# First version of the fused decoder layer: five hand-synchronised engine streams, software-pipelined over 32 batch elements

A Trainium2 kernel in raw Bass, reviewed for correctness before it was run.

## The reference

~~~python
import numpy as np
import jax
import jax.numpy as jnp
def _softmax(x, axis=-1):
    return jax.nn.softmax(x, axis=axis)
def _gelu(x):
    return jax.nn.gelu(x, approximate=True)
def _silu(x):
    return jax.nn.silu(x)
def _sigmoid(x):
    return jax.nn.sigmoid(x)
def _layernorm(x, axis=-1, eps=1e-05):
    m = jnp.mean(x, axis=axis, keepdims=True)
    v = jnp.var(x, axis=axis, keepdims=True)
    return (x - m) / jnp.sqrt(v + eps)
def _scatter_add(tgt, idx, src, axis=0):
    return tgt.at[idx].add(src)
def _segment_sum(src, seg, n):
    return jax.ops.segment_sum(src, seg, n)
kernel_name = 'mk_decoder_preln_d1_seqx_r4_48fa4e'
def setup_inputs(seed: int=0):
    np.random.seed(seed)
    _w = jnp.asarray
    def _rec_inputs():
        import jax
        import jax.numpy as jnp
        _rk = jax.random.key(seed)
        x = -0.0002928 + 1 * jax.random.normal(jax.random.fold_in(_rk, 1), (32, 256, 256), jnp.float32)
        _lenS = 256 - jax.random.randint(jax.random.fold_in(_rk, 7), (32,), 0, max(1, 256 // 4) + 1, jnp.int32)
        _lenS2 = 256 - jax.random.randint(jax.random.fold_in(_rk, 8), (32,), 0, max(1, 256 // 4) + 1, jnp.int32)
        _ctx_1024P = jax.random.normal(jax.random.fold_in(_rk, 11), (32, 16, 256), jnp.float32)
        _ctx_1024c = jax.random.dirichlet(jax.random.fold_in(_rk, 511), 0.3 * jnp.ones((16,), jnp.float32), (32, 256))
        _ctx_1024t = jnp.einsum('bsk,bkd->bsd', _ctx_1024c, _ctx_1024P)
        _ctx_1024t = _ctx_1024t * jax.lax.rsqrt(jnp.mean(jnp.square(_ctx_1024t)) + 1e-12) * 0.953939
        ctx_1024 = -1.39393e-06 + 0.999914 * (_ctx_1024t + 0.3 * jax.random.normal(jax.random.fold_in(_rk, 611), (32, 256, 256), jnp.float32))
        _validS = jnp.arange(256)[None, :] < _lenS[:, None]
        _validS2 = jnp.arange(256)[None, :] < _lenS2[:, None]
        _causal = jnp.tril(jnp.ones((256, 256), dtype=bool))
        mask_BxS_ik0 = jnp.where(jnp.broadcast_to(_validS[:, :], (32, 256)), 0, 1).astype(jnp.int32)
        return (x, ctx_1024, mask_BxS_ik0)
    x, ctx_1024, mask_BxS_ik0 = _rec_inputs()
    def _L0_attn_setup():
        import jax, jax.numpy as jnp
        import numpy as np
        HEAD_DIM = 64
        N_HEADS = 16
        BASE = 10000.0
        SCALES = (1.0, 4.0, 16.0)
        def _avg_cos_sin(T, head_dim, base, scales):
            pos = jnp.arange(T, dtype=jnp.float32)
            i = jnp.arange(head_dim // 2, dtype=jnp.float32)
            coss, sins = ([], [])
            for s in scales:
                freqs = 1.0 / (base * s) ** (2.0 * i / head_dim)
                ang = pos[:, None] * freqs[None, :]
                coss.append(jnp.cos(ang))
                sins.append(jnp.sin(ang))
            return (jnp.mean(jnp.stack(coss), 0), jnp.mean(jnp.stack(sins), 0))
        def _rope(x, cos, sin):
            xe = x[..., 0::2]
            xo = x[..., 1::2]
            re = xe * cos - xo * sin
            ro = xe * sin + xo * cos
            return jnp.stack([re, ro], axis=-1).reshape(x.shape)
        key = jax.random.key(seed)
        ks = jax.random.split(key, 5)
        B, T, D = (2, 512, 256)
        s = 1.0 / np.sqrt(D)
        return {'x': jax.random.normal(ks[0], (B, T, D), dtype=jnp.float32), 'Wq': jax.random.normal(ks[1], (D, N_HEADS * HEAD_DIM), dtype=jnp.float32) * s, 'Wk': jax.random.normal(ks[2], (D, N_HEADS * HEAD_DIM), dtype=jnp.float32) * s, 'Wv': jax.random.normal(ks[3], (D, N_HEADS * HEAD_DIM), dtype=jnp.float32) * s, 'Wo': jax.random.normal(ks[4], (N_HEADS * HEAD_DIM, D), dtype=jnp.float32) * s}
    _L0_attn_all = _L0_attn_setup()
    _L0_attn_in = {k: v for k, v in _L0_attn_all.items() if k in ('Wq', 'Wk', 'Wv', 'Wo')}
    del _L0_attn_all
    def _L0_xattn_setup():
        import jax, jax.numpy as jnp
        import numpy as np
        HEADS = 16
        DIM_HEAD = 64
        SCALE = DIM_HEAD ** (-0.5)
        MASK_NEG = 1000000.0
        def _split_heads(t):
            b, n, _ = t.shape
            return t.reshape(b, n, HEADS, DIM_HEAD).transpose(0, 2, 1, 3)
        key = jax.random.key(seed)
        ks = jax.random.split(key, 6)
        B, N, M, D = (2, 512, 512, 256)
        inner = HEADS * DIM_HEAD
        x = jax.random.normal(ks[0], (B, N, D), dtype=jnp.float32)
        context = jax.random.normal(ks[1], (B, M, D), dtype=jnp.float32)
        mask = jax.random.randint(ks[2], (B, N), 0, 2, dtype=jnp.int32)
        Wq = jax.random.normal(ks[3], (D, inner), dtype=jnp.float32) * D ** (-0.5)
        Wkv = jax.random.normal(ks[4], (D, 2 * inner), dtype=jnp.float32) * D ** (-0.5)
        Wout = jax.random.normal(ks[5], (inner, D), dtype=jnp.float32) * inner ** (-0.5)
        bout = jnp.zeros((D,), dtype=jnp.float32)
        return {'x': x, 'context': context, 'mask': mask, 'Wq': Wq, 'Wkv': Wkv, 'Wout': Wout, 'bout': bout}
    _L0_xattn_all = _L0_xattn_setup()
    _L0_xattn_in = {k: v for k, v in _L0_xattn_all.items() if k in ('Wq', 'Wkv', 'Wout', 'bout')}
    del _L0_xattn_all
    def _L0_ffn_setup():
        import jax, jax.numpy as jnp
        import numpy as np
        TOP_K = 2
        key = jax.random.key(seed)
        k1, k2, k3 = jax.random.split(key, 3)
        B, S, H, E = (4, 512, 256, 8)
        hidden_states = jax.random.normal(k1, (B, S, H), dtype=jnp.float32)
        Wg = jax.random.normal(k2, (H, E), dtype=jnp.float32) * H ** (-0.5)
        We = jax.random.normal(k3, (E, H, H), dtype=jnp.float32) * H ** (-0.5)
        be = jnp.zeros((E, H), dtype=jnp.float32)
        return {'hidden_states': hidden_states, 'Wg': Wg, 'We': We, 'be': be}
    _L0_ffn_all = _L0_ffn_setup()
    _L0_ffn_in = {k: v for k, v in _L0_ffn_all.items() if k in ('Wg', 'We', 'be')}
    del _L0_ffn_all
    return {'x': x, 'ctx_1024': ctx_1024, 'mask_BxS_ik0': mask_BxS_ik0, 'L0_attn_Wq': _L0_attn_in['Wq'], 'L0_attn_Wk': _L0_attn_in['Wk'], 'L0_attn_Wv': _L0_attn_in['Wv'], 'L0_attn_Wo': _L0_attn_in['Wo'], 'L0_xattn_Wq': _L0_xattn_in['Wq'], 'L0_xattn_Wkv': _L0_xattn_in['Wkv'], 'L0_xattn_Wout': _L0_xattn_in['Wout'], 'L0_xattn_bout': _L0_xattn_in['bout'], 'L0_ffn_Wg': _L0_ffn_in['Wg'], 'L0_ffn_We': _L0_ffn_in['We'], 'L0_ffn_be': _L0_ffn_in['be']}
def reference(x, ctx_1024, mask_BxS_ik0, L0_attn_Wq, L0_attn_Wk, L0_attn_Wv, L0_attn_Wo, L0_xattn_Wq, L0_xattn_Wkv, L0_xattn_Wout, L0_xattn_bout, L0_ffn_Wg, L0_ffn_We, L0_ffn_be):
    import jax
    import jax.numpy as jnp
    def _L0_attn_ref(x, Wq, Wk, Wv, Wo):
        import jax, jax.numpy as jnp
        import numpy as np
        HEAD_DIM = 64
        N_HEADS = 16
        BASE = 10000.0
        SCALES = (1.0, 4.0, 16.0)
        def _avg_cos_sin(T, head_dim, base, scales):
            pos = jnp.arange(T, dtype=jnp.float32)
            i = jnp.arange(head_dim // 2, dtype=jnp.float32)
            coss, sins = ([], [])
            for s in scales:
                freqs = 1.0 / (base * s) ** (2.0 * i / head_dim)
                ang = pos[:, None] * freqs[None, :]
                coss.append(jnp.cos(ang))
                sins.append(jnp.sin(ang))
            return (jnp.mean(jnp.stack(coss), 0), jnp.mean(jnp.stack(sins), 0))
        def _rope(x, cos, sin):
            xe = x[..., 0::2]
            xo = x[..., 1::2]
            re = xe * cos - xo * sin
            ro = xe * sin + xo * cos
            return jnp.stack([re, ro], axis=-1).reshape(x.shape)
        B, T, D = x.shape
        H, hd = (N_HEADS, HEAD_DIM)
        q = (x @ Wq).reshape(B, T, H, hd).transpose(0, 2, 1, 3)
        k = (x @ Wk).reshape(B, T, H, hd).transpose(0, 2, 1, 3)
        v = (x @ Wv).reshape(B, T, H, hd).transpose(0, 2, 1, 3)
        cos, sin = _avg_cos_sin(T, hd, BASE, SCALES)
        q = _rope(q, cos, sin)
        k = _rope(k, cos, sin)
        scale = 1.0 / np.sqrt(hd).astype(np.float32)
        attn = jax.nn.softmax(jnp.einsum('bhqd,bhkd->bhqk', q, k) * scale, axis=-1)
        out = jnp.einsum('bhqk,bhkd->bhqd', attn, v)
        out = out.transpose(0, 2, 1, 3).reshape(B, T, H * hd)
        return out @ Wo
    def _L0_xattn_ref(x, context, mask, Wq, Wkv, Wout, bout):
        import jax, jax.numpy as jnp
        import numpy as np
        HEADS = 16
        DIM_HEAD = 64
        SCALE = DIM_HEAD ** (-0.5)
        MASK_NEG = 1000000.0
        def _split_heads(t):
            b, n, _ = t.shape
            return t.reshape(b, n, HEADS, DIM_HEAD).transpose(0, 2, 1, 3)
        kv = context @ Wkv
        k, v = jnp.split(kv, 2, axis=-1)
        q = x @ Wq
        q, k, v = (_split_heads(q), _split_heads(k), _split_heads(v))
        dots = jnp.einsum('bhnd,bhmd->bhnm', q, k) * SCALE
        dots = dots - (1.0 - mask.astype(jnp.float32))[:, None, :, None] * MASK_NEG
        attn = jax.nn.softmax(dots, axis=-1)
        out = jnp.einsum('bhnm,bhmd->bhnd', attn, v)
        b, h, n, d = out.shape
        out = out.transpose(0, 2, 1, 3).reshape(b, n, h * d)
        return out @ Wout + bout
    def _L0_ffn_ref(hidden_states, Wg, We, be):
        import jax, jax.numpy as jnp
        import numpy as np
        TOP_K = 2
        B, S, H = hidden_states.shape
        T = B * S
        x = hidden_states.reshape(T, H)
        probs = jax.nn.softmax(x @ Wg, axis=-1)
        top_vals, top_idx = jax.lax.top_k(probs, TOP_K)
        gates = top_vals / jnp.sum(top_vals, axis=-1, keepdims=True)
        expert_out = jnp.einsum('th,ehd->etd', x, We) + be[:, None, :]
        tok = jnp.arange(T)[:, None]
        sel = expert_out[top_idx, tok, :]
        out = jnp.sum(gates[..., None] * sel, axis=1)
        return out.reshape(B, S, H)
    x = x + _L0_attn_ref(_layernorm(x, axis=-1), L0_attn_Wq, L0_attn_Wk, L0_attn_Wv, L0_attn_Wo)
    x = x + _L0_xattn_ref(_layernorm(x, axis=-1), ctx_1024, mask_BxS_ik0, L0_xattn_Wq, L0_xattn_Wkv, L0_xattn_Wout, L0_xattn_bout)
    x = x + _L0_ffn_ref(_layernorm(x, axis=-1), L0_ffn_Wg, L0_ffn_We, L0_ffn_be)
    return x
_drawn_inputs = setup_inputs
def setup_inputs(seed=0):
    import zlib
    import numpy as np
    out = dict(_drawn_inputs(seed))
    spreads = {'L0_xattn_bout': (0.0, 0.1), 'L0_ffn_be': (0.0, 0.1)}
    factors = {}
    for name, (base, spread) in spreads.items():
        noise = np.random.default_rng([zlib.crc32(name.encode()), seed]).standard_normal(out[name].shape)
        drawn = base * np.exp(spread * noise) if base else spread * noise
        out[name] = jnp.asarray(drawn.astype(out[name].dtype))
    for name, factor in factors.items():
        out[name] = (out[name] * factor).astype(out[name].dtype)
    return out
~~~

## The kernel

A first version; none has passed the check yet.

The kernel runs the whole pre-norm decoder layer (rotary self-attention, masked cross-attention, top-2 mixture of experts) with the weights resident in SBUF, split into float32r high and low parts so that three matmul passes stay close to fp32. Each batch element takes 36 slots. Its head pipeline is interleaved with projection, normalisation, router and expert units of the same, next and previous element. Counting semaphores with a fixed number of increments per element order the engines. Unrolled bodies at -1, 0, 31 and 32 fill and drain the pipeline around one dynamic loop.

~~~python
from contextlib import ExitStack
import numpy as np
import concourse.bass as bass
from concourse import mybir
F32 = mybir.dt.float32
F32R = mybir.dt.float32r
I32 = mybir.dt.int32
U32 = mybir.dt.uint32
ALU = mybir.AluOpType
ACT = mybir.ActivationFunctionType
AX = mybir.AxisListType
B, T, D = 32, 256, 256
H, HD = 16, 64
E = 8
P = 128
NT = T // P
NC = D // P
HG = 4
GW = HG * HD
NG = H // HG
NH = 2 * H
HALF = HD // 2
SCALE = HD ** -0.5
MASK_NEG = 1000000.0
EPS = 1e-5
SLOTS = 36
DRAIN = (16, 20)
P_BUFS = 3
STATS = 4
def head_in(s):
    off, s = divmod(s, SLOTS)
    if DRAIN[0] <= s < DRAIN[1]:
        return None
    return off, (s if s < DRAIN[0] else s - (DRAIN[1] - DRAIN[0])), s
UNITS = {s: [] for s in range(SLOTS)}
for _g, _s, _o in ((1, 0, 0), (2, 4, 0), (3, 8, 0), (0, 32, 1)):
    UNITS[_s] += [("QP", _g, _o)]
    UNITS[_s + 1] += [("QT", _g, _o), ("KP", _g, _o)]
    UNITS[_s + 2] += [("V", _g, _o)]
    UNITS[_s + 3] += [("KT", _g, _o)]
for _s, _u in ((4, ("L3", 0, -1)), (6, ("LG", 0, -1)), (8, ("GT", 0, -1)), (10, ("BI", 0, -1)),
               (10, ("CT", 0, 0)), (12, ("EX", 0, -1)), (12, ("KT", 4, 0)), (13, ("EX", 1, -1)),
               (14, ("V", 4, 0)), (14, ("EX", 2, -1)), (15, ("EX", 3, -1)), (16, ("EX", 4, -1)),
               (16, ("KT", 5, 0)), (17, ("EX", 5, -1)), (18, ("EX", 6, -1)), (19, ("EX", 7, -1)),
               (19, ("L2", 0, 0)), (19, ("V", 5, 0)), (19, ("QT", 4, 0)), (19, ("QT", 5, 0)),
               (24, ("KT", 6, 0)), (25, ("QT", 6, 0)), (26, ("V", 6, 0)),
               (28, ("KT", 7, 0)), (29, ("QT", 7, 0)), (30, ("V", 7, 0)), (30, ("L1", 0, 1))):
    UNITS[_s] += [_u]
FLAT = [u for s in range(SLOTS) for u in UNITS[s]]
def layer(nc, x_d, ctx_d, mask_d, sq_d, sk_d, sv_d, so_d, cq_d, ckv_d, co_d, bout_d, wg_d, we_d,
          be_d, cos_d, sin_d, iota_d, out_d):
    ctx = ExitStack()
    with ctx:
        def sb(name, shape, dt=F32):
            return ctx.enter_context(nc.sbuf_tensor(name, shape, dt))
        class Count:
            def __init__(self, name, per, step=1):
                self.sem = ctx.enter_context(nc.semaphore(name))
                self.per, self.step = per, step
            def up(self, instruction):
                instruction.then_inc(self.sem, self.step)
            def wait(self, engine, b, off, k):
                value = b * (self.per * self.step) + (off * self.per + k) * self.step
                if not (isinstance(b, int) and value <= 0):
                    engine.wait_ge(self.sem, value)
        w_hi = sb("w_hi", [P, 8, NC * H * HD], F32R)
        w_lo = sb("w_lo", [P, 8, NC * H * HD], F32R)
        we_hi = sb("we_hi", [P, NC, E * D], F32R)
        we_lo = sb("we_lo", [P, NC, E * D], F32R)
        wg_f = sb("wg_f", [P, NC, E])
        wg_hi = sb("wg_hi", [P, NC, E], F32R)
        wg_lo = sb("wg_lo", [P, NC, E], F32R)
        rows = sb("rows", [HALF + 1, D + T])
        be_sb, gatesT = rows[0:E, 0:D], rows[0:E, D:D + T]
        bout_row, ones_row = rows[HALF:HALF + 1, 0:D], rows[HALF:HALF + 1, D:D + P]
        cos_sb = sb("cos_sb", [P, NT, HD])
        sin_sb = sb("sin_sb", [P, NT, HD])
        iota_sb = sb("iota_sb", [P, E])
        ident = sb("ident", [P, P])
        neg_half = sb("neg_half", [P, NT])
        x_in = sb("x_in", [P, NT, D])
        x1 = sb("x1", [P, NT, D])
        xn = sb("xn", [P, NT, D])
        ctx_in = sb("ctx_in", [P, NT, D])
        xs_hi, xs_lo = sb("xs_hi", [P, NC, T], F32R), sb("xs_lo", [P, NC, T], F32R)
        xc_hi, xc_lo = sb("xc_hi", [P, NC, T], F32R), sb("xc_lo", [P, NC, T], F32R)
        ct_hi, ct_lo = sb("ct_hi", [P, NC, T], F32R), sb("ct_lo", [P, NC, T], F32R)
        rope_a = sb("rope_a", [P, NT, GW])
        rope_b = sb("rope_b", [P, NT, GW])
        qT_hi, qT_lo = sb("qT_hi", [P, 2, 2, T], F32R), sb("qT_lo", [P, 2, 2, T], F32R)
        kT_hi, kT_lo = sb("kT_hi", [P, 2, 2, T], F32R), sb("kT_lo", [P, 2, 2, T], F32R)
        v_sb = sb("v_sb", [P, 2, NT, GW])
        probs = sb("probs", [P, P_BUFS, NT, T])
        pT = sb("pT", [P, 2, NT, T])
        oT_hi, oT_lo = sb("oT_hi", [P, 2, T], F32R), sb("oT_lo", [P, 2, T], F32R)
        neg_max = sb("neg_max", [P, STATS, NT])
        row_max = sb("row_max", [P, STATS, NT])
        row_sum = sb("row_sum", [P, STATS, NT])
        inv_sum = sb("inv_sum", [P, STATS, NT])
        mask_i = sb("mask_i", [P, NT], I32)
        mask_add = sb("mask_add", [P, NT])
        bn = sb("bn", [P, 3, NT, 6])
        mean_var = sb("mean_var", [P, 3, NT, 2])
        var_eps = sb("var_eps", [P, 3, NT])
        rstd = sb("rstd", [P, 3, NT])
        g_nmax = sb("g_nmax", [P, NT])
        g_exp = sb("g_exp", [P, NT, E])
        g_sum = sb("g_sum", [P, NT])
        g_inv = sb("g_inv", [P, NT])
        g_prob = sb("g_prob", [P, NT, E])
        g_top = sb("g_top", [P, NT, 8])
        g_idx = sb("g_idx", [P, NT, 8], U32)
        g_idf = sb("g_idf", [P, NT, 8])
        g_two = sb("g_two", [P, NT, 1])
        g_rtwo = sb("g_rtwo", [P, NT, 1])
        g_val = sb("g_val", [P, NT, 2])
        g_first = sb("g_first", [P, NT, E])
        g_second = sb("g_second", [P, NT, E])
        gates = sb("gates", [P, NT, E])
        def bank(name):
            return ctx.enter_context(nc.psum_tensor(name, [P, 512], F32))
        score_ps = [bank(f"score_ps{i}") for i in range(2)]
        pT_ps = [bank(f"pT_ps{i}") for i in range(2)]
        unit_ps = [bank(f"unit_ps{i}") for i in range(2)]
        oT_ps = bank("oT_ps")
        wo_ps = bank("wo_ps")
        stage_in = [ctx.enter_context(nc.semaphore(f"stage_in{i}")) for i in range(P_BUFS + 2)]
        small_in = ctx.enter_context(nc.semaphore("small_in"))
        stage_hi = ctx.enter_context(nc.semaphore("stage_hi"))
        stage_done = ctx.enter_context(nc.semaphore("stage_done"))
        wg_split = ctx.enter_context(nc.semaphore("wg_split"))
        consts = ctx.enter_context(nc.semaphore("consts"))
        x_loaded = Count("x_loaded", 1, 16)
        ctx_loaded = Count("ctx_loaded", 1, 16)
        mask_loaded = Count("mask_loaded", 1, 16)
        stored = Count("stored", 1, 16)
        scored = Count("scored", NH)
        probs_turned = Count("probs_turned", NH)
        pv_done = Count("pv_done", NH // 2)
        wo_done = Count("wo_done", 2 * NG)
        unit_done = {k: Count(f"unit_{k}", n) for k, n in
                     (("QK", 2 * NG), ("V", 2 * NG), ("QT", 2 * NG), ("KT", 2 * NG), ("CT", 1), ("L1", 1),
                      ("LC", 2), ("LG", 1), ("GT", 1), ("BI", 1), ("EX", E))}
        exp_done = Count("exp_done", NH)
        pT_ready = Count("pT_ready", NH)
        hi_ready = {k: Count(f"hi_{k}", n) for k, n in
                    (("QT", 2 * NG), ("KT", 2 * NG), ("CT", 1), ("L1", 1), ("LC", 2))}
        oT_hi_ready = Count("oT_hi_ready", 2 * NG)
        v_ready = Count("v_ready", 2 * NG)
        gate_exp = Count("gate_exp", 1)
        max_found = Count("max_found", H)
        max_ready = Count("max_ready", NH)
        inv_ready = Count("inv_ready", NH)
        rope_split = Count("rope_split", 2 * NG)
        lo_ready = {k: Count(f"lo_{k}", n) for k, n in
                    (("QT", 2 * NG), ("KT", 2 * NG), ("CT", 1), ("L1", 1), ("LC", 2))}
        oT_ready = Count("oT_ready", 2 * NG)
        resid_done = [Count(f"resid_done{i}", 1) for i in range(2)]
        x_moved = Count("x_moved", 1)
        mask_ready = Count("mask_ready", 1)
        ln_step = [Count(f"ln_step{i}", 3) for i in range(3)]
        ln_out = [Count(f"ln_out{i}", 1) for i in range(3)]
        gate_max = Count("gate_max", 1)
        gate_step = Count("gate_step", 11)
        gatesT_ready = Count("gatesT_ready", 1)
        bias_added = Count("bias_added", 1)
        expert_added = Count("expert_added", 2 * E)
        probs_ready = Count("probs_ready", NH)
        roped = Count("roped", 2 * NG)
        rope_step = Count("rope_step", 2 * NG)
        rstd_ready = [Count(f"rstd_ready{i}", 1) for i in range(3)]
        def exists(b, off):
            return not isinstance(b, int) or 0 <= b + off < B
        def drained(kind, g):
            if kind in ("QP", "KP"):
                return rope_split, 2 * g + (1 if kind == "QP" else 2)
            if kind in ("QT", "KT"):
                return lo_ready[kind], g + 1
            return {"V": (v_ready, g + 1), "CT": (lo_ready["CT"], 1), "L1": (lo_ready["L1"], 1),
                    "L2": (lo_ready["LC"], 1), "L3": (lo_ready["LC"], 2), "LG": (gate_exp, 1),
                    "GT": (gatesT_ready, 1), "BI": (bias_added, 1), "EX": (expert_added, 2 * g + 2)}[kind]
        def unit_signal(kind, g):
            if kind in ("QP", "KP"):
                return unit_done["QK"], 2 * g + (1 if kind == "QP" else 2)
            if kind in ("L2", "L3"):
                return unit_done["LC"], 1 if kind == "L2" else 2
            return unit_done[kind], g + 1
        def unit_bank(s, n):
            return sum(len(UNITS[i]) for i in range(s)) + n
        def pieces(hi, lo):
            return ((lo[0], hi[1]), (hi[0], lo[1]), (hi[0], hi[1]))
        stages = [probs[:, i, :, :].rearrange("p a n -> p (a n)") for i in range(P_BUFS)] + \
                 [pT[:, i, :, :].rearrange("p a n -> p (a n)") for i in range(2)]
        def stage_list():
            out = []
            for m, (w, c0) in enumerate(((sq_d, 0), (sk_d, 0), (sv_d, 0), (so_d, None), (cq_d, 0),
                                         (ckv_d, 0), (ckv_d, H * HD), (co_d, None))):
                for j in range(4):
                    if c0 is None:
                        src = w[2 * j * P:(2 * j + 2) * P, :].rearrange("(c p) n -> p c n", p=P)
                    else:
                        c, n = divmod(j, 2)
                        src = w[c * P:(c + 1) * P, c0 + n * 512:c0 + (n + 1) * 512]
                    out.append((src, w_hi[:, m, j * 512:(j + 1) * 512], w_lo[:, m, j * 512:(j + 1) * 512]))
            for c in range(NC):
                for j in range(E // 2):
                    src = we_d[2 * j:2 * j + 2, c * P:(c + 1) * P, :].rearrange("e p n -> p e n")
                    out.append((src, we_hi[:, c, j * 512:(j + 1) * 512], we_lo[:, c, j * 512:(j + 1) * 512]))
            return out
        STAGES = stage_list()
        SMALL = 5
        def w_part(m, part):
            return (w_hi if part == 0 else w_lo)[:, m, :]
        def split(hi, lo):
            return hi, lo
        def bodies(engine, body):
            body(-1)
            body(0)
            with engine.Fori(1, B - 1) as b:
                body(b)
            body(B - 1)
            body(B)
        block = ctx.enter_context(nc.Block())
        @block.sync
        def _(sp):
            for j, (src, _, _) in enumerate(STAGES):
                slot = j % len(stages)
                if j >= len(stages):
                    sp.wait_ge(stage_done, j - len(stages) + 1)
                dst = stages[slot]
                if len(src.shape) == 3:
                    dst = dst.rearrange("p (c n) -> p c n", c=2)
                sp.dma_start(dst, src).then_inc(stage_in[slot], 16)
            def body(b):
                if exists(b, 1):
                    unit_done["CT"].wait(sp, b, 0, 1)
                    ctx_loaded.up(sp.dma_start(ctx_in[:], ctx_d[b + 1].rearrange("(t p) d -> p t d", p=P)))
                    mask_ready.wait(sp, b, 0, 1)
                    mask_loaded.up(sp.dma_start(mask_i[:], mask_d[b + 1]))
                if exists(b, -1):
                    expert_added.wait(sp, b, -1, 2 * E)
                    stored.up(sp.dma_start(out_d[b - 1].rearrange("(t p) d -> p t d", p=P), x1[:]))
                if exists(b, 1):
                    x_moved.wait(sp, b, 0, 1)
                    x_loaded.up(sp.dma_start(x_in[:], x_d[b + 1].rearrange("(t p) d -> p t d", p=P)))
            bodies(sp, body)
            sp.wait_ge(stored.sem, 16 * B)
        @block.tensor
        def _(pe):
            pe.wait_ge(stage_done, len(STAGES))
            pe.wait_ge(wg_split, 2)
            pe.wait_ge(consts, 4)
            def token_major(ps, src_hi, src_lo, m, g):
                for t in range(NT):
                    n = 0
                    for c in range(NC):
                        for a, w in pieces((src_hi, w_hi), (src_lo, w_lo)):
                            cols = c * H * HD + g * GW
                            last = nc.tensor.matmul(ps[:, t * GW:(t + 1) * GW], a[:, c, t * P:(t + 1) * P],
                                                    w[:, m, cols:cols + GW], start=n == 0, stop=n == 3 * NC - 1)
                            n += 1
                return last
            def dim_major(ps, src_hi, src_lo, m, g):
                for j in range(2):
                    n = 0
                    for c in range(NC):
                        for w, a in pieces((w_hi, src_hi), (w_lo, src_lo)):
                            cols = c * H * HD + g * GW + j * P
                            last = nc.tensor.matmul(ps[:, j * T:(j + 1) * T], w[:, m, cols:cols + P],
                                                    a[:, c, :], start=n == 0, stop=n == 3 * NC - 1)
                            n += 1
                return last
            def turn(ps, src):
                for c in range(2):
                    for t in range(NT):
                        last = nc.tensor.transpose(ps[:, c * T + t * P:c * T + (t + 1) * P],
                                                   src[:, t, c * P:(c + 1) * P], ident[:])
                return last
            def unit(b, s, n, kind, g, off):
                at = unit_bank(s, n)
                ps = unit_ps[at % 2]
                back, boff = at - 2 if at >= 2 else None, 0
                prev = at
                while True:
                    prev -= 1
                    if prev < 0:
                        prev, boff = len(FLAT) - 1, boff - 1
                    if boff < -1:
                        break
                    if prev % 2 == at % 2:
                        pk, pg, po = FLAT[prev]
                        if exists(b, po + boff):
                            sem, k = drained(pk, pg)
                            sem.wait(pe, b, po + boff, k)
                            break
                if kind in ("QP", "KP") or (kind == "V" and g < NG):
                    lo_ready["L1"].wait(pe, b, off, 1)
                    m = {"QP": 0, "KP": 1, "V": 2}[kind]
                    last = token_major(ps, xs_hi, xs_lo, m, g)
                elif kind == "V":
                    lo_ready["CT"].wait(pe, b, off, 1)
                    last = token_major(ps, ct_hi, ct_lo, 6, g - NG)
                elif kind in ("QT", "KT") and g < NG:
                    roped.wait(pe, b, off, 2 * g + (1 if kind == "QT" else 2))
                    last = turn(ps, rope_a)
                elif kind == "QT":
                    lo_ready["LC"].wait(pe, b, off, 1)
                    last = dim_major(ps, xc_hi, xc_lo, 4, g - NG)
                elif kind == "KT":
                    lo_ready["CT"].wait(pe, b, off, 1)
                    last = dim_major(ps, ct_hi, ct_lo, 5, g - NG)
                elif kind == "CT":
                    ctx_loaded.wait(pe, b, off, 1)
                    last = turn(ps, ctx_in)
                elif kind in ("L1", "L2", "L3"):
                    ln_out[int(kind[1]) - 1].wait(pe, b, off, 1)
                    last = turn(ps, xn)
                elif kind == "LG":
                    lo_ready["LC"].wait(pe, b, off, 2)
                    for t in range(NT):
                        i = 0
                        for c in range(NC):
                            for a, w in pieces((xc_hi, wg_hi), (xc_lo, wg_lo)):
                                last = nc.tensor.matmul(ps[:, t * E:(t + 1) * E], a[:, c, t * P:(t + 1) * P],
                                                        w[:, c, :], start=i == 0, stop=i == 3 * NC - 1)
                                i += 1
                elif kind == "GT":
                    gate_step.wait(pe, b, off, 11)
                    for t in range(NT):
                        last = nc.tensor.transpose(ps[0:E, t * P:(t + 1) * P], gates[:, t, :], ident[:])
                elif kind == "BI":
                    gatesT_ready.wait(pe, b, off, 1)
                    for t in range(NT):
                        last = nc.tensor.matmul(ps[:, t * D:(t + 1) * D], gatesT[:, t * P:(t + 1) * P],
                                                be_sb, start=True, stop=True)
                else:
                    j, t = divmod(g, NT)
                    i = 0
                    for c in range(NC):
                        for a, w in pieces((xc_hi, we_hi), (xc_lo, we_lo)):
                            last = nc.tensor.matmul(ps[:], a[:, c, t * P:(t + 1) * P],
                                                    w[:, c, j * 512:(j + 1) * 512],
                                                    start=i == 0, stop=i == 3 * NC - 1)
                            i += 1
                sem, _ = unit_signal(kind, g)
                sem.up(last)
            def scores(b, s, h):
                g, hl = divmod(h, HG)
                back = next(head_in(s - i) for i in (2, 4, 6, 8) if head_in(s - i))
                (exp_done if back[1] < H else max_ready).wait(pe, b, back[0], back[1] + 1)
                if hl == 0:
                    lo_ready["QT"].wait(pe, b, 0, g + 1)
                    lo_ready["KT"].wait(pe, b, 0, g + 1)
                r, c = HD * (hl % 2), hl // 2
                for t in range(NT):
                    for i, (q, k) in enumerate(pieces((qT_hi, kT_hi), (qT_lo, kT_lo))):
                        last = nc.tensor.matmul(score_ps[s % 2][:, t * T:(t + 1) * T],
                                                q[r:r + HD, g % 2, c, t * P:(t + 1) * P],
                                                k[r:r + HD, g % 2, c, :], start=i == 0, stop=i == 2)
                scored.up(last)
            def turn_probs(b, s):
                off, h, hs = head_in(s - 2)
                if not exists(b, off):
                    return
                back = next(head_in(s - 2 - i) for i in (2, 4, 6, 8) if head_in(s - 2 - i))
                pT_ready.wait(pe, b, back[0], back[1] + 1)
                probs_ready.wait(pe, b, off, h + 1)
                for k in range(NT):
                    for t in range(NT):
                        last = nc.tensor.transpose(pT_ps[s % 2][:, k * T + t * P:k * T + (t + 1) * P],
                                                   probs[:, hs % P_BUFS, t, k * P:(k + 1) * P], ident[:])
                probs_turned.up(last)
            def values(b, s):
                off, h, _ = head_in(s - 3)
                if not exists(b, off):
                    return
                g, hl = divmod(h, HG)
                pT_ready.wait(pe, b, off, h + 2)
                if hl == 0:
                    v_ready.wait(pe, b, off, g + 1)
                    oT_ready.wait(pe, b, off, g)
                for k in range(NT):
                    for i in range(2):
                        slot = (s - 1 + i) % 2
                        last = nc.tensor.matmul(oT_ps[i * HD:(i + 1) * HD, (hl // 2) * T:(hl // 2 + 1) * T],
                                                v_sb[:, g % 2, k, (hl + i) * HD:(hl + i + 1) * HD],
                                                pT[:, slot, k, :], start=k == 0, stop=k == NT - 1,
                                                skip_group_check=True)
                pv_done.up(last)
            def project(b, s):
                off, h, _ = head_in(s - 3)
                if not exists(b, off):
                    return
                g = h // HG
                if g == 0:
                    resid_done[1].wait(pe, b, off - 1, 1)
                if g == NG:
                    resid_done[0].wait(pe, b, off, 1)
                oT_ready.wait(pe, b, off, g + 1)
                m = 3 if g < NG else 7
                gg = g % NG
                for t in range(NT):
                    for c in range(2):
                        for i, (o, w) in enumerate(pieces((oT_hi, w_hi), (oT_lo, w_lo))):
                            cols = (2 * gg + c) * D
                            last = nc.tensor.matmul(wo_ps[:, t * D:(t + 1) * D], o[:, c, t * P:(t + 1) * P],
                                                    w[:, m, cols:cols + D],
                                                    start=gg == 0 and t == 0 and c == 0 and i == 0,
                                                    stop=gg == NG - 1 and c == 1 and i == 2,
                                                    skip_group_check=True)
                    if g == 2 * NG - 1:
                        last = nc.tensor.matmul(wo_ps[:, t * D:(t + 1) * D], ones_row, bout_row,
                                                start=False, stop=True, skip_group_check=True)
                wo_done.up(last)
            def body(b):
                for s in range(SLOTS):
                    here = head_in(s)
                    if here and exists(b, 0):
                        scores(b, s, here[1])
                    if head_in(s - 2):
                        turn_probs(b, s)
                    for n, (kind, g, off) in enumerate(UNITS[s]):
                        if exists(b, off):
                            unit(b, s, n, kind, g, off)
                    if s % 2 and head_in(s - 3):
                        values(b, s)
                    if s % 4 == 2 and head_in(s - 3):
                        project(b, s)
            bodies(pe, body)
        @block.scalar
        def _(act):
            for dst, src in ((wg_f[:], wg_d.rearrange("(c p) e -> p c e", p=P)), (be_sb, be_d),
                             (bout_row, bout_d), (iota_sb[:], iota_d),
                             (cos_sb[:], cos_d), (sin_sb[:], sin_d)):
                act.dma_start(dst, src).then_inc(small_in, 16)
            for j, (_, hi, _) in enumerate(STAGES):
                act.wait_ge(stage_in[j % len(stages)], 16 * (j // len(stages) + 1))
                nc.scalar.activation(hi, stages[j % len(stages)], ACT.Copy).then_inc(stage_hi, 1)
            act.wait_ge(small_in, 96)
            nc.scalar.activation(wg_hi[:], wg_f[:], ACT.Copy).then_inc(wg_split, 1)
            act.wait_ge(stage_done, len(STAGES))
            def body(b):
                for s in range(SLOTS):
                    turned = head_in(s - 2)
                    if turned and exists(b, turned[0]):
                        off, h, _ = turned
                        back = next(head_in(s - 2 - i) for i in (2, 4, 6, 8) if head_in(s - 2 - i))
                        pv_done.wait(act, b, back[0], back[1] // 2 + 1)
                        probs_turned.wait(act, b, off, h + 1)
                        pT_ready.up(nc.scalar.activation(
                            pT[:, s % 2, :, :].rearrange("p a n -> p (a n)"), pT_ps[s % 2][:], ACT.Copy))
                    here = head_in(s)
                    if here and exists(b, 0):
                        h = here[1]
                        back = next(head_in(s - i) for i in (3, 6, 9) if head_in(s - i))
                        probs_turned.wait(act, b, back[0], back[1] + 1)
                        max_ready.wait(act, b, 0, h + 1)
                        for t in range(NT):
                            dst = probs[:, s % P_BUFS, t, :]
                            src = score_ps[s % 2][:, t * T:(t + 1) * T] if h < H else dst
                            last = nc.scalar.activation(dst, src, ACT.Exp, bias=neg_max[:, h % STATS, t:t + 1],
                                                        accum_out=row_sum[:, h % STATS, t:t + 1])
                        exp_done.up(last)
                    for n, (kind, g, off) in enumerate(UNITS[s]):
                        if not exists(b, off):
                            continue
                        ps = unit_ps[unit_bank(s, n) % 2]
                        if kind in ("QP", "KP", "GT", "BI", "EX"):
                            continue
                        if kind == "LG":
                            gate_max.wait(act, b, off, 1)
                            for t in range(NT):
                                last = nc.scalar.activation(g_exp[:, t, :], ps[:, t * E:(t + 1) * E], ACT.Exp,
                                                            bias=g_nmax[:, t:t + 1], accum_out=g_sum[:, t:t + 1])
                            gate_exp.up(last)
                            continue
                        sem, k = unit_signal(kind, g)
                        sem.wait(act, b, off, k)
                        if kind == "V":
                            v_ready.up(nc.scalar.activation(
                                v_sb[:, g % 2, :, :].rearrange("p a n -> p (a n)"), ps[:], ACT.Copy))
                            continue
                        hi = {"QT": qT_hi, "KT": kT_hi, "CT": ct_hi, "L1": xs_hi}.get(kind, xc_hi)
                        hi = hi[:, g % 2, :, :] if kind in ("QT", "KT") else hi[:]
                        ready = hi_ready[kind if kind in hi_ready else "LC"]
                        ready.up(nc.scalar.activation(hi.rearrange("p a n -> p (a n)"), ps[:], ACT.Copy,
                                                      scale=SCALE if kind == "QT" else 1.0))
                    if s % 4 == 1 and head_in(s - 3) and exists(b, head_in(s - 3)[0]):
                        off, h, _ = head_in(s - 3)
                        pv_done.wait(act, b, off, h // 2 + 1)
                        oT_hi_ready.up(nc.scalar.activation(oT_hi[:].rearrange("p a n -> p (a n)"), oT_ps[:],
                                                            ACT.Copy))
            bodies(act, body)
        @block.vector
        def _(dve):
            nc.vector.memset(ones_row, 1.0).then_inc(consts, 1)
            for j, (_, hi, lo) in enumerate(STAGES):
                dve.wait_ge(stage_hi, j + 1)
                nc.vector.tensor_tensor(lo, stages[j % len(stages)], hi.bitcast(F32),
                                        ALU.subtract).then_inc(stage_done, 1)
            dve.wait_ge(wg_split, 1)
            nc.vector.tensor_tensor(wg_lo[:], wg_f[:], wg_hi[:].bitcast(F32),
                                    ALU.subtract).then_inc(wg_split, 1)
            dve.wait_ge(small_in, 96)
            def layer_norm_stats(b, off, i, src):
                for t in range(NT):
                    last = nc.vector.bn_stats(bn[:, i, t, :], src[:, t, :])
                ln_step[i].up(last)
                ln_step[i].wait(dve, b, off, 1)
                for t in range(NT):
                    last = nc.vector.bn_aggr(mean_var[:, i, t, :], bn[:, i, t, :])
                ln_step[i].up(last)
                ln_step[i].wait(dve, b, off, 2)
                ln_step[i].up(nc.vector.tensor_scalar(var_eps[:, i, :], mean_var[:, i, :, 1], EPS, None, ALU.add))
            def layer_norm_apply(b, off, i, src, before):
                sem, boff, k = before
                sem.wait(dve, b, boff, k)
                rstd_ready[i].wait(dve, b, off, 1)
                for t in range(NT):
                    last = nc.vector.tensor_scalar(xn[:, t, :], src[:, t, :], mean_var[:, i, t, 0:1],
                                                   rstd[:, i, t:t + 1], ALU.subtract, ALU.mult)
                ln_out[i].up(last)
            def gates_of(b, off):
                k = [0]
                def step(ins):
                    k[0] += 1
                    gate_step.up(ins)
                    gate_step.wait(dve, b, off, k[0])
                gate_exp.wait(dve, b, off, 1)
                step(nc.vector.reciprocal(g_inv[:], g_sum[:]))
                step(nc.vector.tensor_tensor(g_prob[:], g_exp[:],
                                             g_inv[:].unsqueeze(2).to_broadcast([P, NT, E]), ALU.mult))
                for t in range(NT):
                    last = nc.vector.max(g_top[:, t, :], g_prob[:, t, :])
                step(last)
                for t in range(NT):
                    last = nc.vector.max_index(g_idx[:, t, :], g_top[:, t, :], g_prob[:, t, :])
                step(last)
                step(nc.vector.tensor_copy(g_idf[:], g_idx[:]))
                step(nc.vector.tensor_tensor(g_two[:], g_top[:, :, 0:1], g_top[:, :, 1:2], ALU.add))
                step(nc.vector.reciprocal(g_rtwo[:], g_two[:]))
                step(nc.vector.tensor_tensor(g_val[:], g_top[:, :, 0:2], g_rtwo[:].to_broadcast([P, NT, 2]),
                                             ALU.mult))
                for t in range(NT):
                    last = nc.vector.tensor_scalar(g_first[:, t, :], iota_sb[:], g_idf[:, t, 0:1],
                                                   g_val[:, t, 0:1], ALU.is_equal, ALU.mult)
                step(last)
                for t in range(NT):
                    last = nc.vector.tensor_scalar(g_second[:, t, :], iota_sb[:], g_idf[:, t, 1:2],
                                                   g_val[:, t, 1:2], ALU.is_equal, ALU.mult)
                step(last)
                gate_step.up(nc.vector.tensor_tensor(gates[:], g_first[:], g_second[:], ALU.add))
            def row_maximum(b, s, h):
                scored.wait(dve, b, 0, h + 1)
                ps = score_ps[s % 2]
                if h < H:
                    max_ready.up(nc.vector.tensor_reduce(neg_max[:, h % STATS, :], ps[:].rearrange("p (t n) -> p t n", t=NT),
                                                         AX.X, ALU.max, negate=True))
                    return
                back = next(head_in(s - i) for i in (3, 6, 9) if head_in(s - i))
                probs_turned.wait(dve, b, back[0], back[1] + 1)
                if h == H:
                    mask_ready.wait(dve, b, 0, 1)
                for t in range(NT):
                    last = nc.vector.tensor_scalar(probs[:, s % P_BUFS, t, :], ps[:, t * T:(t + 1) * T],
                                                   mask_add[:, t:t + 1], None, ALU.add, ALU.max,
                                                   accum_out=row_max[:, h % STATS, t:t + 1])
                max_found.up(last)
                max_found.wait(dve, b, 0, h - H + 1)
                max_ready.up(nc.vector.tensor_scalar(neg_max[:, h % STATS, :], row_max[:, h % STATS, :], -1.0, None, ALU.mult))
            def unit(b, s, n, kind, g, off):
                ps = unit_ps[unit_bank(s, n) % 2]
                sem, k = unit_signal(kind, g)
                if kind in ("QP", "KP"):
                    sem.wait(dve, b, off, k)
                    if kind == "KP":
                        unit_done["QT"].wait(dve, b, off, g + 1)
                    else:
                        unit_done["KT"].wait(dve, b, off if g else off - 1, g if g else NG)
                    heads = ps[:].rearrange("p (t h n) -> p t h n", t=NT, h=HG)
                    for dst, table in ((rope_a, cos_sb), (rope_b, sin_sb)):
                        last = nc.vector.tensor_tensor(dst[:].rearrange("p t (h n) -> p t h n", h=HG), heads,
                                                       table[:].unsqueeze(2).to_broadcast([P, NT, HG, HD]),
                                                       ALU.mult)
                    rope_split.up(last)
                elif kind in ("QT", "KT", "CT", "L1", "L2", "L3"):
                    key = kind if kind in hi_ready else "LC"
                    hi_ready[key].wait(dve, b, off, k)
                    hi, lo = {"QT": (qT_hi, qT_lo), "KT": (kT_hi, kT_lo), "CT": (ct_hi, ct_lo),
                              "L1": (xs_hi, xs_lo)}.get(kind, (xc_hi, xc_lo))
                    hi, lo = (x[:, g % 2, :, :] if kind in ("QT", "KT") else x[:] for x in (hi, lo))
                    hi, lo = (x.rearrange("p a n -> p (a n)") for x in (hi, lo))
                    if kind == "QT":
                        last = nc.vector.scalar_tensor_tensor(lo, ps[:], SCALE, hi.bitcast(F32),
                                                              ALU.mult, ALU.subtract)
                    else:
                        last = nc.vector.tensor_tensor(lo, ps[:], hi.bitcast(F32), ALU.subtract)
                    lo_ready[key].up(last)
                elif kind == "LG":
                    sem.wait(dve, b, off, k)
                    gate_max.up(nc.vector.tensor_reduce(g_nmax[:], ps[:, 0:NT * E].rearrange("p (t n) -> p t n", t=NT),
                                                        AX.X, ALU.max, negate=True))
                elif kind == "GT":
                    sem.wait(dve, b, off, k)
                    gatesT_ready.up(nc.vector.tensor_copy(gatesT, ps[0:E, 0:T]))
                elif kind == "BI":
                    sem.wait(dve, b, off, k)
                    bias_added.up(nc.vector.tensor_tensor(x1[:], ps[:].rearrange("p (t n) -> p t n", t=NT),
                                                          x1[:], ALU.add))
                elif kind == "EX":
                    sem.wait(dve, b, off, k)
                    j, t = divmod(g, NT)
                    for e in range(2):
                        if g < NT and e == 0:
                            bias_added.wait(dve, b, off, 1)
                        else:
                            expert_added.wait(dve, b, off, 2 * g + 1 if e else 2 * (g - NT) + 2)
                        expert_added.up(nc.vector.scalar_tensor_tensor(
                            x1[:, t, :], ps[:, e * D:(e + 1) * D], gates[:, t, 2 * j + e:2 * j + e + 1],
                            x1[:, t, :], ALU.mult, ALU.add))
            def residual(b, off, i):
                wo_done.wait(dve, b, off, NG * (i + 1))
                x = (x_in, x1)[i]
                if i == 0:
                    x_loaded.wait(dve, b, off, 1)
                resid_done[i].up(nc.vector.tensor_tensor(x[:], wo_ps[:].rearrange("p (t n) -> p t n", t=NT),
                                                         x[:], ALU.add))
                resid_done[i].wait(dve, b, off, 1)
            def body(b):
                for s in range(SLOTS):
                    summed = head_in(s - 1)
                    if summed and exists(b, summed[0]):
                        exp_done.wait(dve, b, summed[0], summed[1] + 1)
                        inv_ready.up(nc.vector.reciprocal(inv_sum[:, summed[1] % STATS, :],
                                                          row_sum[:, summed[1] % STATS, :]))
                    here = head_in(s)
                    if here and exists(b, 0):
                        row_maximum(b, s, here[1])
                    if s == 19 and exists(b, 0):
                        layer_norm_apply(b, 0, 1, x_in, (unit_done["LC"], -1, 2))
                    if s == 4 and exists(b, -1):
                        layer_norm_apply(b, -1, 2, x1, (unit_done["L1"], 0, 1))
                    if s == 29 and exists(b, 1):
                        layer_norm_apply(b, 1, 0, x_in, (unit_done["LC"], 0, 1))
                    for n, (kind, g, off) in enumerate(UNITS[s]):
                        if exists(b, off):
                            unit(b, s, n, kind, g, off)
                    if s % 4 == 1 and head_in(s - 3) and exists(b, head_in(s - 3)[0]):
                        off, h, _ = head_in(s - 3)
                        g = h // HG
                        oT_hi_ready.wait(dve, b, off, g + 1)
                        oT_ready.up(nc.vector.tensor_tensor(oT_lo[:].rearrange("p a n -> p (a n)"), oT_ps[:],
                                                            oT_hi[:].rearrange("p a n -> p (a n)").bitcast(F32),
                                                            ALU.subtract))
                    if s == 7 and exists(b, -1):
                        gates_of(b, -1)
                    if s == 18 and exists(b, 0):
                        residual(b, 0, 0)
                        layer_norm_stats(b, 0, 1, x_in)
                        mask_loaded.wait(dve, b, 0, 1)
                        mask_ready.up(nc.vector.tensor_scalar(mask_add[:], mask_i[:], -1.0, MASK_NEG,
                                                              ALU.add, ALU.mult))
                    if s == 3 and exists(b, -1):
                        residual(b, -1, 1)
                        layer_norm_stats(b, -1, 2, x1)
                    if s == 22 and exists(b, 0):
                        stored.wait(dve, b, -1, 1)
                        x_moved.up(nc.vector.tensor_copy(x1[:], x_in[:]))
                    if s == 28 and exists(b, 1):
                        x_loaded.wait(dve, b, 1, 1)
                        layer_norm_stats(b, 1, 0, x_in)
            bodies(dve, body)
        @block.gpsimd
        def _(pool):
            nc.gpsimd.memset(neg_half[:], -0.5).then_inc(consts, 1)
            nc.gpsimd.memset(ident[:], 0.0).then_inc(consts, 1)
            pool.wait_ge(consts, 3)
            nc.gpsimd.affine_select(out=ident[:], in_=ident[:], compare_op=ALU.not_equal, fill=1.0, base=0,
                                    pattern=[[-1, P]], channel_multiplier=1).then_inc(consts, 1)
            def standard_deviation(b, off, i):
                ln_step[i].wait(pool, b, off, 3)
                rstd_ready[i].up(nc.gpsimd.tensor_tensor(rstd[:, i, :], var_eps[:, i, :], neg_half[:], ALU.pow))
            def body(b):
                for s in range(SLOTS):
                    summed = head_in(s - 1)
                    if summed and exists(b, summed[0]):
                        off, h, hs = summed
                        inv_ready.wait(pool, b, off, h + 1)
                        block_ = probs[:, hs % P_BUFS, :, :]
                        probs_ready.up(nc.gpsimd.tensor_tensor(
                            block_, block_, inv_sum[:, h % STATS, :].unsqueeze(2).to_broadcast([P, NT, T]), ALU.mult))
                    for kind, g, off in UNITS[s]:
                        if kind in ("QP", "KP") and exists(b, off):
                            k = 2 * g + (1 if kind == "QP" else 2)
                            rope_split.wait(pool, b, off, k)
                            a = rope_a[:].rearrange("p t (h e n) -> p (t h) e n", h=HG, e=2)
                            r = rope_b[:].rearrange("p t (h e n) -> p (t h) e n", h=HG, e=2)
                            nc.gpsimd.tensor_tensor(a[:, :, 0, :], a[:, :, 0, :], r[:, :, 1, :], ALU.add)
                            roped.up(nc.gpsimd.tensor_tensor(a[:, :, 1, :], a[:, :, 1, :], r[:, :, 0, :], ALU.add))
                    if s == 18 and exists(b, 0):
                        standard_deviation(b, 0, 1)
                    if s == 3 and exists(b, -1):
                        standard_deviation(b, -1, 2)
                    if s == 28 and exists(b, 1):
                        standard_deviation(b, 1, 0)
            bodies(pool, body)
def rotary_tables():
    pos = np.arange(T, dtype=np.float32)
    i = np.arange(HALF, dtype=np.float32)
    cos, sin = [], []
    for scale in (1.0, 4.0, 16.0):
        freqs = (np.float32(1.0) / np.float32(10000.0 * scale) ** (np.float32(2.0) * i / np.float32(HD)))
        ang = pos[:, None] * freqs[None, :].astype(np.float32)
        cos.append(np.cos(ang))
        sin.append(np.sin(ang))
    cos = np.mean(np.stack(cos), 0, dtype=np.float32)
    sin = np.mean(np.stack(sin), 0, dtype=np.float32)
    def by_partition(a):
        return np.ascontiguousarray(a.reshape(NT, P, HD).transpose(1, 0, 2), np.float32)
    return by_partition(np.concatenate([cos, cos], 1)), by_partition(np.concatenate([sin, -sin], 1))
def kernel(**inputs):
    import concourse.bacc as bacc
    from concourse.bass_utils import run_bass_kernel_spmd as run
    def even_first(w):
        w = np.asarray(w)
        return np.ascontiguousarray(w.reshape(D, H, HALF, 2).transpose(0, 1, 3, 2).reshape(D, H * HD))
    cos, sin = rotary_tables()
    arrays = {
        "x": inputs["x"], "ctx": inputs["ctx_1024"],
        "mask": np.asarray(inputs["mask_BxS_ik0"]).reshape(B, NT, P).transpose(0, 2, 1),
        "sq": even_first(inputs["L0_attn_Wq"]), "sk": even_first(inputs["L0_attn_Wk"]),
        "sv": inputs["L0_attn_Wv"], "so": inputs["L0_attn_Wo"],
        "cq": inputs["L0_xattn_Wq"], "ckv": inputs["L0_xattn_Wkv"], "co": inputs["L0_xattn_Wout"],
        "bout": np.asarray(inputs["L0_xattn_bout"]).reshape(1, D),
        "wg": inputs["L0_ffn_Wg"], "we": inputs["L0_ffn_We"], "be": inputs["L0_ffn_be"],
        "cos": cos, "sin": sin,
        "iota": np.tile(np.arange(E, dtype=np.float32), (P, 1)),
    }
    arrays = {k: np.ascontiguousarray(v) for k, v in arrays.items()}
    nc = bacc.Bacc("TRN2", target_bir_lowering=False, num_devices=1,
                   dynamic_dma_scratch_size=64)
    args = [nc.dram_tensor(f"dram_{k}", a.shape, mybir.dt.from_np(a.dtype), kind="ExternalInput").ap()
            for k, a in arrays.items()]
    out = nc.dram_tensor("layer_out", (B, T, D), F32, kind="ExternalOutput").ap()
    layer(nc, *args, out)
    r = run(nc, [{f"dram_{k}": a for k, a in arrays.items()}], core_ids=[0])
    return r.results[0]["layer_out"]
~~~

## The check

The check is the build for the chip, then a run in the instruction-level simulator with its race detector on. The run must end, and the outputs must be finite and agree with the reference within bounds. The ways it can end:

A. it passes
B. a data race: two accesses to the same memory (SBUF, PSUM or DRAM) that nothing orders, a PSUM bank conflict among them
C. a semaphore race: a wait that different increments can meet, or an increment or clear that is not ordered with a wait and can change what the wait sees
D. deadlock or hang: instructions wait on each other for ever, whether the build finds the cycle, the simulator stops, or the run times out
E. NaN or inf turns up in an output or on the way
F. wrong values: finite, but they differ from the reference by more than the check allows
G. a read of memory that was never written or still holds another tile's data, or an access out of bounds
H. the build refuses the kernel: no space, an operand or instruction that the hardware rules do not allow, or a check of the builder such as low-precision accumulation
I. the chip stops the program with an error

## The review, before the run

**Space.** The SBUF tensors sum to about 228,000 bytes per partition, against 229,376 active on trn2. This fits only because `dynamic_dma_scratch_size=64` shrinks the reserve. Eight PSUM banks and about 70 semaphores are used.

**Prologue.** There are 40 stages over five slots. A slot is refilled only after `stage_done` of its last user. `small_in` gets 6 × 16 = 96. `consts` has exactly three increments before the Pool wait and a fourth after it. These are safe.

**Score and probability buffers.** `scores` waits for `exp_done` two heads back, or `max_ready` for cross heads, where DVE has already copied the scores out. The lookback (2, 4, 6, 8) crosses the drain with the right parity: slot 20 finds head 14. The `probs` lookback (3, 6, 9) keeps the modulo-3 slot, since 36 divides by 3. `pT` waits for `pv_done` of its previous user. The four-deep statistics are covered by `exp_done` of the preceding head, which DVE awaits first. These are safe.

**Unit banks.** There are 47 units, an odd number, so units 46 and 0 share a bank. The backward search in PE `unit` compares real parity across the body boundary and skips absent units. This is safe.

**PSUM accumulation.** In `wo_ps` only the first matmul of a block has start set. The second column half finds its written-bits clear and overwrites, as the Trainium skill's PSUM page allows. The two `oT_ps` groups open together lie in different quadrants. `resid_done` guards bank reuse.

**Two-slot operands.** `qT`, `kT` and `v_sb` are rewritten only after PE has passed the last reader of group g-2. For example, KT6 at slot 24 follows group 4's scores at 20–23. `oT_hi` is safe because `pv_done` follows the earlier projection in PE order.

**Rope, router, mask.** The even-first layout agrees with the `[sin, -sin]` table. The `gates_of` function makes 11 increments. The mask addition reproduces the reference's fp32 rounding near 1e6. `x_in`, `x1` and `ctx_in` are handed over through `x_moved`, `stored` and the CT count.

**Epilogue waits, the least trusted place.** `Count.wait` computes `b * per + off * per + k` and drops only nonpositive integer values. It does not test whether the awaited batch exists. Most callers use the same offset as their own work, which `exists` has tested. `layer_norm_apply` is different, because its `before` argument has an independent offset.

- Slot 19 uses `(unit_done["LC"], -1, 2)`. For b=0 this is 0 and is skipped; for b=31 it is 62, which is reached.
- Slot 29 uses `(unit_done["LC"], 0, 1)`. For b=-1 it is skipped; for b=30 it is 61, which is reached.
- Slot 4 uses `layer_norm_apply(b, -1, 2, x1, (unit_done["L1"], 0, 1))` under `exists(b, -1)`. The work is for b-1, but the wait is for L1 of batch b.

In body 32, `exists(32, -1)` is true, so slot 4 runs. `unit_done["L1"]` has `per` 1, so the wait is 32 + 0 + 1 = 33. L1 is scheduled as `(30, ("L1", 0, 1))` and PE issues it only when `exists(b, 1)`. That is b = -1 to 30, which gives 32 increments. There is no L1 for batch 32, so the semaphore stops at 32.

DVE therefore stops in body 32 before the last feed-forward normalisation. PE then waits for `ln_out[2]` in L3 of batch 31, ACT for that unit, and SP for `expert_added` of batch 31 before its last store. Nothing else increments this semaphore, and no later line releases the wait.

The wait is meant to protect `xn` from L1's read. In body 32 the last reader is L2 of batch 31, so no L1 wait is needed there.

**Earlier failures considered.** No unordered pair was found in bodies -1 to 31. Same-engine DVE reads of fresh results carry waits. The remaining risk is a builder rule: the tight SBUF, `pow` on GpSimd, or `accum_out` with `ALU.max`.

Chances: A 2%, B 3%, C 1%, D 86%, E 1%, F 2%, G 1%, H 4%, I 0%.

Forecast: D

## The result

The version deadlocked.

~~~text
DeadlockException: Deadlock detected!
simulate(): machine quiescent with 18 timeline(s) still parked — deadlock:
  core 0 I-172: parked on SemWait { wait: SyncWait { sync_type: semaphore, id: 163, ant_name: Some("expert_added"), wait_mode: sem_ge_imm, wait_value: Some(512), wait_reg: None }, receive_overhead_ns: 0 }
  core 0 I-3580: parked on DeviceAcquire { device: Engine { engine: PE, component: WAIT_STAGE }, role: OTHER, parts: DeviceParts { mask: 65535, mode: 0 } }
  core 0 I-3580: parked on SemWait { wait: SyncWait { sync_type: semaphore, id: 158, ant_name: Some("ln_out2"), wait_mode: sem_ge_imm, wait_value: Some(32), wait_reg: None }, receive_overhead_ns: 29 }
  core 0 I-3581: parked on DeviceAcquire { device: Engine { engine: PE, component: WAIT_STAGE }, role: OTHER, parts: DeviceParts { mask: 65535, mode: 0 } }
  core 0 I-3582: parked on DeviceAcquire { device: Engine { engine: PE, component: WAIT_STAGE }, role: OTHER, parts: DeviceParts { mask: 65535, mode: 0 } }
  core 0 I-3583: parked on DeviceAcquire { device: Engine { engine: PE, component: WAIT_STAGE }, role: OTHER, parts: DeviceParts { mask: 65535, mode: 0 } }
  core 0 I-3585: parked on DeviceAcquire { device: Engine { engine: PE, component: WAIT_STAGE }, role: OTHER, parts: DeviceParts { mask: 65535, mode: 0 } }
  core 0 I-4776: parked on SemWait { wait: SyncWait { sync_type: semaphore, id: 124, ant_name: Some("unit_LC"), wait_mode: sem_ge_imm, wait_value: Some(64), wait_reg: None }, receive_overhead_ns: 8 }
  core 0 I-4778: parked on DeviceAcquire { device: Engine { engine: Activation, component: WAIT_STAGE }, role: OTHER, parts: DeviceParts { mask: 65535, mode: 0 } }
  core 0 I-4779: parked on DeviceAcquire { device: Engine { engine: Activation, component: WAIT_STAGE }, role: OTHER, parts: DeviceParts { mask: 65535, mode: 0 } }
  core 0 I-6196: parked on SemWait { wait: SyncWait { sync_type: semaphore, id: 123, ant_name: Some("unit_L1"), wait_mode: sem_ge_imm, wait_value: Some(33), wait_reg: None }, receive_overhead_ns: 11 }
  core 0 I-6660: parked on DeviceAcquire { device: Engine { engine: Activation, component: WAIT_STAGE }, role: OTHER, parts: DeviceParts { mask: 65535, mode: 0 } }
  core 0 I-6672: parked on SemWait { wait: SyncWait { sync_type: semaphore, id: 96, ant_name: Some("barrier_Pool_Activation_PE_DVE_SP_gather"), wait_mode: sem_ge_imm, wait_value: Some(4), wait_reg: None }, receive_overhead_ns: 8 }
  The program has branches, so an instruction said to be still to come may never run.
[cut]
~~~

## The repair

A later version passed the same check. Against the failing version:

~~~diff
--- before.py
+++ after.py
@@ -502,11 +502,14 @@
             nc.vector.tensor_tensor(wg_lo[:], wg_f[:], wg_hi[:].bitcast(F32),
                                     ALU.subtract).then_inc(wg_split, 1)
             dve.wait_ge(small_in, 96)
+            def plain_wait():
+                dve.wait_ge(stage_done, len(STAGES))
             def layer_norm_stats(b, off, i, src):
                 for t in range(NT):
                     last = nc.vector.bn_stats(bn[:, i, t, :], src[:, t, :])
                 ln_step[i].up(last)
                 ln_step[i].wait(dve, b, off, 1)
+                plain_wait()
                 for t in range(NT):
                     last = nc.vector.bn_aggr(mean_var[:, i, t, :], bn[:, i, t, :])
                 ln_step[i].up(last)
@@ -530,9 +533,11 @@
                 step(nc.vector.reciprocal(g_inv[:], g_sum[:]))
                 step(nc.vector.tensor_tensor(g_prob[:], g_exp[:],
                                              g_inv[:].unsqueeze(2).to_broadcast([P, NT, E]), ALU.mult))
+                plain_wait()
                 for t in range(NT):
                     last = nc.vector.max(g_top[:, t, :], g_prob[:, t, :])
                 step(last)
+                plain_wait()
                 for t in range(NT):
                     last = nc.vector.max_index(g_idx[:, t, :], g_top[:, t, :], g_prob[:, t, :])
                 step(last)
@@ -639,7 +644,8 @@
                     if s == 19 and exists(b, 0):
                         layer_norm_apply(b, 0, 1, x_in, (unit_done["LC"], -1, 2))
                     if s == 4 and exists(b, -1):
-                        layer_norm_apply(b, -1, 2, x1, (unit_done["L1"], 0, 1))
+                        before = (unit_done["L1"], 0, 1) if exists(b, 0) else (unit_done["LC"], -1, 1)
+                        layer_norm_apply(b, -1, 2, x1, before)
                     if s == 29 and exists(b, 1):
                         layer_norm_apply(b, 1, 0, x_in, (unit_done["LC"], 0, 1))
                     for n, (kind, g, off) in enumerate(UNITS[s]):
~~~

## Which parts matter

Each of these was run through the same check:

- only the part of the repair at lines 505 to 505 (from `def layer_norm_stats(b, off, i, src):`) of the failing version: deadlocked, as before
- only the part of the repair at lines 642 to 642 (from `layer_norm_apply(b, -1, 2, x1, (unit_done["L1"], 0, 1))`) of the failing version: passed the check

## Why

**The fault.** `Count.wait` turns a request into a number and skips it only when that number is a nonpositive integer. It never asks whether the awaited batch element exists. DVE's `body` contains:

`if s == 4 and exists(b, -1):`
`layer_norm_apply(b, -1, 2, x1, (unit_done["L1"], 0, 1))`

The guard tests batch b-1, while the wait asks for L1 of batch b. `unit_done["L1"]` has `per` 1 and `step` 1, so the value is b + 1.

**Supply.** L1 is placed by `(30, ("L1", 0, 1))`, and PE issues it only under `exists(b, off)` with offset 1. Body -1 gives one increment, body 0 gives one, the loop over b = 1 to 30 gives thirty, and body 31 gives none. The total is 32, all earlier in PE's code than body 32.

**Demand.** In body 32 `exists(32, -1)` is true, so DVE asks for 33. The tool prints this as `unit_L1` with `wait_value: Some(33)`. No instruction remains that raises it.

**How the rest stops.** The waits below come in code order within body 32.

- SP waits first, before storing batch 31. Its value is 32 × 16 - 16 + 16 = 512, printed for `expert_added`. The increments come from DVE's EX units from slot 12 on.
- DVE waits at slot 4, before the `tensor_scalar` calls whose last one raises `ln_out[2]` for the 32nd time.
- PE waits at slot 4 in L3 of batch 31, for 32 - 1 + 1 = 32 on `ln_out2`.
- ACT waits at slot 4 for that L3. With `per` 2 the value is 64 - 2 + 2 = 64, printed for `unit_LC`.

ACT waits for PE, PE waits for DVE, and SP waits for DVE. DVE waits for an increment that no remaining instruction makes, so this is a missing increment rather than a cycle. The `WAIT_STAGE` entries fit instructions queued behind these waits. The `barrier_Pool_Activation_PE_DVE_SP_gather` entry fits an engine that has finished its stream.

**The repair.** The cure is the choice of `before`: the old wait if `exists(b, 0)`, otherwise `(unit_done["LC"], -1, 1)`. In body 32 the second asks for 64 - 2 + 1 = 63. By then PE has L2 of batches 0 to 31 and L3 of batches 0 to 30 in its stream, which is 32 + 31 = 63 increments. The 63rd is L2 of batch 31 at slot 19 of body 31. That unit is the last reader of `xn` when no L1 follows, so the new wait can be met and orders the overwrite of `xn` after that read. By the code, DVE is already behind that read: its own L2 unit at slot 19 of body 31 waits for `hi_ready["LC"]` at 63, which ACT raises after waiting for `unit_LC` at 63. This cures the fault and does not merely silence the check. The part at line 642 alone passed.

**Unrelated lines.** `plain_wait` and its calls are not needed here, since the check passed without them. The part at line 505 alone deadlocked as before. `plain_wait` waits for `stage_done` to reach `len(STAGES)`, which DVE's own prologue raises, so it could not supply an L1 increment.

**Not settled.** The runs do not show what the `plain_wait` calls are for. The listing is cut, so only some of the 18 parked timelines can be matched.

## On a chip

The chip would hang as well: by the code's counts nothing ever raises `unit_L1` to 33, and the last element's output is never stored. The Trainium skill's page on debugging hangs names unsatisfiable semaphore waits as a cause of kernel hangs, which end in an execute timeout. No chip run is shown.

## The review in hindsight

The forecast was right, and so was the cause. The deciding step was comparing the batch tested by the guard, `exists(b, -1)`, with the batch named in the separate `before` argument. The review then counted both sides in body 32: "the wait is 32 + 0 + 1 = 33" against 32 increments. It evaluated the other two `layer_norm_apply` calls at their edge bodies and cleared them. The chain it predicted through `ln_out[2]`, L3 on ACT and `expert_added` on SP appears in the tool output.

It also said of body 32 that "the last reader is L2 of batch 31, so no L1 wait is needed there". That agrees with the code. The overwrite of `xn` must follow that L2 read, and DVE's own wait for `hi_ready["LC"]` in body 31 already puts it there through ACT. The repair states the same order directly with the `LC` wait for 63. A version with the wait simply dropped was not run.

Its clearances for bodies -1 to 31 are supported by the passing run of the part at line 642.

## What to carry to other kernels

In a software pipeline with unrolled fill and drain bodies, evaluate every wait at the first and last body, and compare its value with the number of increments the producer's own guard allows. A guard on the consumer's batch does not by itself show that a wait with a different offset can be met. When the usual last reader of a shared buffer is absent in the drain, find who read it last there, and before removing the wait check that some other wait orders the overwrite after that read; if none does, wait for that reader.
